# A change to a kernel

A Trainium2 kernel in raw Bass. Each change is traced through the code before it is run; then its result is given, and at the end why.

## The inputs

The reference program's inputs, by name, type and shape:

~~~text
L0_attn_x: float32 [4, 512, 128]
L0_attn_Wq: float32 [128, 128]
L0_attn_Wk: float32 [128, 128]
L0_attn_Wv: float32 [128, 128]
L0_attn_Wo: float32 [128, 128]
L0_ffn_Wqkv: float32 [6, 128, 3072]
L0_ffn_q_scale: float32 [6, 64]
L0_ffn_k_scale: float32 [6, 64]
L0_ffn_Wo: float32 [6, 1024, 128]
L0_ffn_ln_g: float32 [6, 128]
L0_ffn_ln_b: float32 [6, 128]
L0_ffn_W1: float32 [6, 128, 682]
L0_ffn_b1: float32 [6, 682]
L0_ffn_W2: float32 [6, 341, 128]
L0_ffn_b2: float32 [6, 128]
~~~

## The kernel

This version passes the check below. Parts that the changes do not touch are left out, as marked.

~~~python
import numpy as np
import concourse.bass as bass
from concourse import mybir
from contextlib import ExitStack
F32 = mybir.dt.float32
F16 = mybir.dt.float16
BF16 = mybir.dt.bfloat16
ALU = mybir.AluOpType
ACT = mybir.ActivationFunctionType
AX = mybir.AxisListType
P = 128
DIM = 128
BATCHES, SEQ = 4, 512
TOKENS = BATCHES * SEQ
DEPTH = 6
HEADS, DH, WIN = 16, 64, 32
INNER = HEADS * DH
PAIRS = HEADS // 2
TILES = SEQ // P
WPT = P // WIN
KEYS = 2 * WIN
CH = 512
HPC = CH // DH
# ... lines 24 to 26 left out
HID = int(DIM * 4 * 2 / 3)
FCH = [(0, 128), (128, 128), (256, HID - 256)]
LN_EPS = 1e-5
GH, GD = 16, 8
HPG = 4
GROUPS = GH // HPG
SIG_EPS = 1e-6
LAYER_TILES = BATCHES * TILES
TILE_LEAD, BATCH_LEAD, LAYER_LEAD = 4, 4, 1
TR_LEAD = 2
def tile_done(T, j=0, per=1):
    return (T + TILE_LEAD) * per + (j + 1)
def batch_done(B, j=0, per=1):
    return (B + BATCH_LEAD) * per + (j + 1)
def layer_done(L, j=0, per=1):
    return (L + LAYER_LEAD) * per + (j + 1)
def build(nc, x_in, gWq, gWk, gWv, gWo, Wqkv, q_scale, k_scale, Wo, ln_g, ln_b, W1, b1, W2, b2,
          rope_in, ident_in, mask_in, slot_in, sel_in, out):
    ctx = ExitStack()
    with ctx:
# ... lines 47 to 49 left out
        identb = sb("identb", [P, P], BF16)
        maskf = sb("maskf", [P, 2, KEYS])
        maskb = sb("maskb", [P, 2, KEYS], BF16)
        mean_w = sb("mean_w", [P, P])
        ones_w = sb("ones_w", [P, P])
# ... lines 55 to 59 left out
        xs = sb("xs", [P, BATCHES, SEQ])
# ... lines 61 to 63 left out
        wo_sb = sb("wo_sb", [P, PAIRS, DIM])
        w1_sb = sb("w1_sb", [P, 2 * HID])
        w2_sb = sb("w2_sb", [P, 3, DIM])
        b1_sb = sb("b1_sb", [P, 2, 3])
        vec = sb("vec", [P, 3])
# ... lines 69 to 81 left out
        qT = sb("qT", [P, 2, PAIRS, P])
        kT = sb("kT", [P, 2, PAIRS, WIN + P])
# ... lines 84 to 90 left out
        oT = sb("oT", [P, PAIRS, SEQ])
        f_in = sb("f_in", [P, SEQ])
        xc = sb("xc", [P, SEQ])
        sqd = sb("sqd", [P, SEQ])
        veps = sb("veps", [P, TILES])
        rstd = sb("rstd", [P, TILES])
        diag = sb("diag", [P, TILES, P])
        xn = sb("xn", [P, SEQ])
        xg = sb("xg", [P, SEQ])
        gel = sb("gel", [P, 2, SEQ])
        hid = sb("hid", [P, 3, SEQ])
        ps = [ctx.enter_context(nc.psum_tensor(f"ps{i}", [P, 512], F32)) for i in range(8)]
        proj, tr, sc, ov = ps[0:2], ps[2:4], ps[4:6], ps[6:8]
# ... lines 104 to 108 left out
        def tsem(name, per):
            s = sem(name)
            tile_sems[name] = (s, per * TILE_LEAD)
            return s
# ... lines 113 to 116 left out
        def lsem(name, credit):
            s = sem(name)
            tile_sems[name] = (s, credit)
            return s
# ... lines 121 to 127 stand in the diff
        act_sq = tsem("act_sq", 4)
        act_v = tsem("act_v", 4)
        act_tr = lsem("act_tr", TR_LEAD)
        act_exp = tsem("act_exp", 1)
        dve_n2 = tsem("dve_n2", 4)
        dve_rot = tsem("dve_rot", 4)
        dve_qkn = tsem("dve_qkn", 4)
        dve_max = tsem("dve_max", 2)
        dve_sub = tsem("dve_sub", 2)
# ... lines 137 to 141 left out
        pool_carry = tsem("pool_carry", 1)
        act_in = bsem("act_in", 2)
        dve_in = bsem("dve_in", 2)
        pe_wo = bsem("pe_wo")
        dve_x1 = bsem("dve_x1")
        act_fin = bsem("act_fin", 2)
        pe_mean = bsem("pe_mean")
        dve_xc = bsem("dve_xc")
        act_sqd = bsem("act_sqd")
        pe_var = bsem("pe_var")
        dve_veps = bsem("dve_veps")
# ... lines 153 to 155 left out
        dve_xn = bsem("dve_xn")
        act_xg = bsem("act_xg")
        pe_gate = bsem("pe_gate", 3)
        pe_up = bsem("pe_up", 3)
        act_gelu = bsem("act_gelu", 3)
        dve_hid = bsem("dve_hid", 3)
        pe_w2 = bsem("pe_w2")
# ... lines 163 to 168 stand in the diff
        dve_tab = lsem("dve_tab", TILES)
        passed = {}
        def wait_apart(eng, semaphore, value):
            eng.wait_ge(semaphore, value)
            eng.sem_inc(passed[eng], 1)
# ... lines 174 to 231 left out
        def norm_block(add_half, normed):
            base = Norm.n
            Norm.n += BATCHES
            with nc.Block() as block:
# ... lines 236 to 273 left out
                def _(pe):
                    for b in range(BATCHES):
# ... lines 276 to 279 left out
                        for i in range(TILES):
                            last = pe.matmul(proj[1][:, i:i + 1], sqd[:, i * P:(i + 1) * P], mean_w[:, 0:1],
# ... lines 282 to 286 left out
        def stack(half):
            L0 = half * DEPTH
            def dma_block(sp):
                with sp.Fori(0, DEPTH) as l:
                    L = l + L0
                    sp.wait_ge(dve_wlo, layer_done(L - 1, 5, 6))
                    sp.dma_start(w_stage[:, :], Wqkv[bass.ds(l, 1), :, :].rearrange("a p n -> p (a n)")).then_inc(w_loaded, 16)
                    sp.wait_ge(dve_tab, layer_done(L - 1, TILES - 1, TILES))
                    for i, src in enumerate((q_scale, k_scale)):
                        row = src[bass.ds(l, 1), :]
                        hd = DH // 2
# ... lines 298 to 305 stand in the diff
                        for k in range(2):
                            sp.dma_start(b1_sb[0:n, k, f:f + 1],
# ... lines 308 to 321 stand in the diff
                            last = pe.transpose(tr[c % 2][:, i * P:(i + 1) * P], qkn[:, p, c, i * P:(i + 1) * P], ident[:, :])
                        last.then_inc(pe_tqk, 1)
                def three_pass(dst, cols, wcols):
                    pe.matmul(dst, in_hi[:, cols], wcols(w_hi), start=True, stop=False)
                    pe.matmul(dst, in_hi[:, cols], wcols(w_lo), start=False, stop=False)
                    return pe.matmul(dst, in_lo[:, cols], wcols(w_hi), start=False, stop=True)
                def a_qk(T, s, c, free):
                    for sm, v in free:
# ... lines 330 to 343 stand in the diff
                        for par in range(2):
# ... lines 345 to 367 stand in the diff
                    for g in range(2):
                        tr_fill(n + g)
                        for i in range(4):
# ... lines 371 to 377 stand in the diff
                    r = slice(par * KEYS, (par + 1) * KEYS)
                    for pair in range(PAIRS):
                        for w in range(WPT):
                            last = pe.matmul(ov[par][w * WIN:(w + 1) * WIN, pair * DH:(pair + 1) * DH],
                                             pT[r, pair, w * WIN:(w + 1) * WIN], vw[r, p, w, pair * DH:(pair + 1) * DH],
                                             start=True, stop=True, skip_group_check=True)
                    last.then_inc(pe_pv, 1)
                def tout(T, n):
                    pe.wait_ge(dve_on, tile_done(T, 1, 2))
                    for g in range(2):
                        tr_fill(n + g)
                        for i in range(4):
# ... lines 390 to 495 stand in the diff
                    T_batch[0] = B
                    T = B * TILES
                    n = n_half if first else n_half + (B - L0 * BATCHES) * 32 - 10
                    for s in range(4):
                        n = step(L, new_layer and s == 0, (B - 1, prev_layer), T + s, s, n, True,
                                 not first or s >= 1, not first or s >= 2, not first)
# ... lines 502 to 504 left out
                with pe.Fori(1, DEPTH) as l:
                    L = l + L0
                    body(L, L * BATCHES, True, False, L - 1)
                    with pe.Fori(1, BATCHES) as b:
                        body(L, L * BATCHES + b, False, False, L)
                n = n_half + 8 * DEPTH * LAYER_TILES - 10
                L = L0 + DEPTH - 1
                Te = (L + 1) * LAYER_TILES
# ... lines 513 to 534 stand in the diff
                        if c == 2:
                            act.wait_ge(pool_carry, tile_done(T - 1))
                        dst = qT[:, p, g:g + 4, :] if c < 2 else kT[:, p, g:g + 4, WIN:WIN + P]
                        act.activation(dst, src, ACT.Copy).then_inc(act_tr, 1)
                def exps(T, p):
# ... lines 540 to 548 stand in the diff
                    act.wait_ge(pe_wo, batch_done(B - 1))
                    for g in range(2):
                        act.wait_ge(pe_to, tile_done(T, g, 2))
                        act.activation(oT[:, 4 * g:4 * g + 4, s * P:(s + 1) * P],
                                       tr[g][:, :].rearrange("p (n t) -> p n t", n=4), ACT.Copy).then_inc(act_tr, 1)
                def store_prob(T):
                    act.wait_ge(pe_pv, tile_done(T - 1, 1, 2))
                    for g in range(2):
                        act.wait_ge(pe_tp, tile_done(T, g, 2))
                        act.activation(pT[:, 4 * g:4 * g + 4, :],
                                       tr[g][:, :].rearrange("p (n t) -> p n t", n=4), ACT.Copy).then_inc(act_tr, 1)
                def f_input(B, xb):
                    act.wait_ge(dve_x1, batch_done(B))
                    act.wait_ge(dve_xc, batch_done(B - 1))
                    h = DIM // 2
                    act.activation(f_in[0:h, :], xs[0:h, xb, :], ACT.Copy).then_inc(act_fin, 1)
                    act.activation(f_in[h:DIM, 1:SEQ], xs[h:DIM, xb, 0:SEQ - 1], ACT.Copy).then_inc(act_fin, 1)
                def f_square(B):
# ... lines 567 to 573 stand in the diff
                def f_gelu(B):
# ... lines 575 to 613 stand in the diff
                        for c in range(6):
                            act.activation(w_hi[:, c * CH:(c + 1) * CH], w_stage[:, c * CH:(c + 1) * CH], ACT.Copy,
                                           scale=W_SCALE).then_inc(act_whi, 1)
# ... lines 617 to 638 stand in the diff
                    return ap.unsqueeze(2).broadcast_to([P, HPC, n])
                def rotary(T, s, c):
                    k = 0 if c < 2 else 2
                    hd = DH // 2
                    b = c % 2
                    dve.wait_ge(act_sq, tile_done(T, c, 4))
# ... lines 645 to 655 left out
                    dve.tensor_tensor(a2[:, :, hd:DH], src[:, :, 0:hd], sin[:, :, hd:DH], ALU.mult).then_inc(dve_rot, 1)
                def normalise(T, s, c):
                    dve.wait_ge(pool_add, tile_done(T, c, 4))
                    dve.wait_ge(pool_r, tile_done(T, 2 * c + 1, 8))
                    if c == 0:
                        dve.wait_ge(pe_tqk, tile_done(T - 2, 3, 4))
# ... lines 662 to 672 stand in the diff
                        dve.wait_ge(dve_max, tile_done(T, par, 2))
                        dve.tensor_tensor(prob[:, p, :, par, :], src, bc(smax[:, par, :], KEYS), ALU.subtract).then_inc(dve_sub, 1)
                def sums(T, p):
                    dve.wait_ge(act_exp, tile_done(T))
                    dve.wait_ge(dve_rs, tile_done(T - 2))
                    dve.tensor_reduce(psumr[:, p, :], prob[:, p, :, :, :].rearrange("q n a k -> q (n a) k"),
                                      axis=AX.X, op=ALU.add).then_inc(dve_sum, 1)
                    dve.wait_ge(dve_sum, tile_done(T))
                    dve.wait_ge(dve_on, tile_done(T - 2, 1, 2))
                    dve.reciprocal(rsum[:, p, :], psumr[:, p, :]).then_inc(dve_rs, 1)
                def out_norm(T, p):
                    dve.wait_ge(dve_rs, tile_done(T))
                    dve.wait_ge(pe_to, tile_done(T - 1, 1, 2))
                    for par in range(2):
                        dve.wait_ge(pe_pv, tile_done(T, par, 2))
                        dve.tensor_tensor(on[:, :, par, :], ov[par][:, :].rearrange("q (n d) -> q n d", d=DH),
                                          bc(rsum[:, p, :].rearrange("q (n a) -> q n a", a=2)[:, :, par], DH),
# ... lines 690 to 704 stand in the diff
                    dve.tensor_tensor(diag[:, :, :], ident[:, :].unsqueeze(1).broadcast_to([P, TILES, P]),
                                      rstd[:, :].unsqueeze(2).broadcast_to([P, TILES, P]), ALU.mult).then_inc(dve_diag, 1)
# ... lines 707 to 761 stand in the diff
                        for c in range(6):
                            dve.wait_ge(act_whi, layer_done(L, c, 6))
                            dve.scalar_tensor_tensor(w_lo[:, c * CH:(c + 1) * CH], w_stage[:, c * CH:(c + 1) * CH], W_SCALE,
                                                     w_hi[:, c * CH:(c + 1) * CH], ALU.mult, ALU.subtract).then_inc(dve_wlo, 1)
                    split_in(B, xb)
                    if new_layer:
                        dve.wait_ge(t_loaded, (L + 1) * (16 * T_DMAS))
# ... lines 769 to 777 left out
                with dve.Fori(1, DEPTH) as l:
                    L = l + L0
# ... lines 780 to 783 left out
                Te = (B + 1) * TILES
# ... lines 785 to 793 left out
            def pool_program(pool):
                passed[pool] = passed_pool
                def chunk(T, c):
                    b = c % 2
                    pool.wait_ge(dve_n2, tile_done(T, c, 4))
                    wait_apart(pool, pool_r, tile_done(T - 1, 2 * c + 1, 8))
                    pool.tensor_scalar(n2f[:, c, :], n2[:, c, :], NORM_FLOOR, None, ALU.max).then_inc(pool_r, 1)
                    pool.wait_ge(pool_r, tile_done(T, 2 * c, 8))
                    pool.wait_ge(dve_qkn, tile_done(T - 1, c, 4))
                    pool.tensor_tensor(rn[:, c, :], n2f[:, c, :], half_neg[:, :], ALU.pow).then_inc(pool_r, 1)
                    pool.wait_ge(dve_rot, tile_done(T, c, 4))
# ... lines 805 to 811 stand in the diff
                        pool.tensor_copy(kT[:, p, :, 0:WIN], kT[:, 1 - p, :, P:P + WIN]).then_inc(pool_carry, 1)
                def f_rstd(B):
                    pool.wait_ge(dve_veps, batch_done(B))
                    pool.wait_ge(dve_diag, batch_done(B - 1))
                    pool.tensor_tensor(rstd[:, :], veps[:, :], half_neg[:, 0:TILES], ALU.pow).then_inc(pool_rstd, 1)
                def body(B, first):
                    T0 = B * TILES
                    for s in range(4):
                        T = T0 + s
                        chunk(T, 0)
                        chunk(T, 1)
                        if s:
                            fills = n_half + 4 if first and s == 1 else n_half + (B - L0 * BATCHES) * 32 + (8 * s - 10 + 4)
# ... lines 825 to 833 stand in the diff
                    body(i + L0 * BATCHES, False)
                f_rstd((L0 + DEPTH) * BATCHES - 1)
# ... lines 836 to 1013 left out
    for sc, mul in ((scale, 8.0), (1.0 / scale, 1.0)):
# ... lines 1015 to 1022 left out
    first = inner.copy()
# ... lines 1024 to 1056 left out
~~~

## The check

Each version is built for the chip and then run in the instruction-level simulator with its race detector on. The run must end, and the outputs must be finite and agree with the reference within bounds. A version can fail by a data race, a semaphore race, a deadlock, NaN or inf, wrong values, a read of memory that it has not written, or a refusal by the build. The simulator fills memory that was never written with NaN and refuses most reads of bytes that still belong to an earlier tile.

## Change 1, to the kernel above

~~~diff
--- before.py
+++ after.py
@@ -121,7 +121,7 @@
         pe_qk = tsem("pe_qk", 4)
         pe_v = tsem("pe_v", 4)
         pe_tqk = tsem("pe_tqk", 4)
-        pe_s = tsem("pe_s", 1)
+        pe_s = tsem("pe_s", 2)
         pe_tp = tsem("pe_tp", 2)
         pe_pv = tsem("pe_pv", 2)
         pe_to = tsem("pe_to", 2)
@@ -163,6 +163,7 @@
         dve_x2 = bsem("dve_x2")
         w_loaded = lsem("w_loaded", 16)
         f_loaded = lsem("f_loaded", 0)
+        wo_loaded = lsem("wo_loaded", 0)
         t_loaded = lsem("t_loaded", 0)
         act_whi = lsem("act_whi", 6)
         dve_wlo = lsem("dve_wlo", 6)
@@ -298,8 +299,9 @@
                         sp.dma_start(qks[:, 2 * i, :], row.broadcast_to([P, DH])).then_inc(t_loaded, 16)
                         sp.dma_start(qks[:, 2 * i + 1, 0:hd], row[:, hd:DH].broadcast_to([P, hd])).then_inc(t_loaded, 16)
                         sp.dma_start(qks[:, 2 * i + 1, hd:DH], row[:, 0:hd].broadcast_to([P, hd])).then_inc(t_loaded, 16)
+                    sp.wait_ge(pe_wo, batch_done(BATCHES * L - 1))
+                    sp.dma_start(wo_sb[:, :, :], Wo[bass.ds(l, 1), :, :].rearrange("a (c p) n -> p (a c) n", p=P)).then_inc(wo_loaded, 16)
                     sp.wait_ge(dve_x2, batch_done(BATCHES * L - 1))
-                    sp.dma_start(wo_sb[:, :, :], Wo[bass.ds(l, 1), :, :].rearrange("a (c p) n -> p (a c) n", p=P)).then_inc(f_loaded, 16)
                     sp.dma_start(w1_sb[:, :], W1[bass.ds(l, 1), :, :].rearrange("a p n -> p (a n)")).then_inc(f_loaded, 16)
                     for f, (o, n) in enumerate(FCH):
                         sp.dma_start(w2_sb[0:n, f, :], W2[bass.ds(l, 1), o:o + n, :].rearrange("a p n -> p (a n)")).then_inc(f_loaded, 16)
@@ -308,14 +310,14 @@
                                          b1[bass.ds(l, 1), k * HID + o:k * HID + o + n].rearrange("a p -> p a")).then_inc(f_loaded, 16)
                     for i, src in enumerate((ln_g, ln_b, b2)):
                         sp.dma_start(vec[:, i:i + 1], src[bass.ds(l, 1), :].rearrange("a p -> p a")).then_inc(f_loaded, 16)
-            F_DMAS = 2 + 3 * len(FCH) + 3
+            F_DMAS = 1 + 3 * len(FCH) + 3
             T_DMAS = 6
             def pe_program(pe):
                 passed[pe] = passed_pe
                 def tr_fill(n):
                     pe.wait_ge(act_tr, n + (TR_LEAD - 1))
-                def tqk(T, p, n):
-                    for c in range(4):
+                def tqk(T, p, cs, n):
+                    for c in cs:
                         tr_fill(n + c)
                         pe.wait_ge(dve_qkn, tile_done(T, c, 4))
                         for i in range(4):
@@ -330,14 +332,10 @@
                         pe.wait_ge(sm, v)
                     cols = slice(WIN + s * P, WIN + (s + 1) * P)
                     three_pass(proj[c % 2][:, :], cols, lambda w: w[:, c * CH:(c + 1) * CH]).then_inc(pe_qk, 1)
-                def values(T, s, free0, free1):
-                    for j in range(WPT):
-                        if j == 0:
-                            for sm, v in free0:
-                                pe.wait_ge(sm, v)
-                        elif j == 1:
-                            for sm, v in free1:
-                                pe.wait_ge(sm, v)
+                def values(T, s, windows):
+                    for j in windows:
+                        if j < 2:
+                            pe.wait_ge(act_sq, tile_done(T, j + 2, 4))
                         else:
                             pe.wait_ge(act_v, tile_done(T, j - 2, 4))
                         cols = slice(WIN * (WPT * s + j), WIN * (WPT * s + j) + KEYS)
@@ -345,23 +343,24 @@
                             last = three_pass(proj[j % 2][par * KEYS:(par + 1) * KEYS, :], cols,
                                               lambda w: w[:, 2 * INNER:].rearrange("p (n a d) -> p n a d", a=2, d=DH)[:, :, par, :])
                         last.then_inc(pe_v, 1)
-                def scores(T, s, n):
+                def scores(T, s, par, n, free):
                     p = s % 2
-                    pe.wait_ge(dve_sub, tile_done(T - 1, 1, 2))
-                    pe.wait_ge(act_tr, n + TR_LEAD)
-                    pe.wait_ge(pool_carry, tile_done(T))
-                    for par in range(2):
-                        pe.matmul(sc[par][:, :], identb[:, :],
-                                  maskb[:, 1 if s == 0 else 0, :].unsqueeze(1).broadcast_to([P, HPC, KEYS]),
-                                  start=True, stop=False, skip_group_check=True)
+                    for sm, v in free:
+                        pe.wait_ge(sm, v)
+                    pe.wait_ge(dve_sub, tile_done(T - 1, par, 2))
+                    if par == 0:
+                        pe.wait_ge(act_tr, n + TR_LEAD)
+                        pe.wait_ge(pool_carry, tile_done(T))
+                    pe.matmul(sc[par][:, :], identb[:, :],
+                              maskb[:, 1 if s == 0 else 0, :].unsqueeze(1).broadcast_to([P, HPC, KEYS]),
+                              start=True, stop=False, skip_group_check=True)
+                    r = slice(par * DH, (par + 1) * DH)
                     for pair in range(PAIRS):
-                        for par in range(2):
-                            r = slice(par * DH, (par + 1) * DH)
-                            for w in range(WPT):
-                                last = pe.matmul(sc[par][w * WIN:(w + 1) * WIN, pair * KEYS:(pair + 1) * KEYS],
-                                                 qT[r, p, pair, w * WIN:(w + 1) * WIN],
-                                                 kT[r, p, pair, w * WIN:w * WIN + KEYS],
-                                                 start=False, stop=True, skip_group_check=True)
+                        for w in range(WPT):
+                            last = pe.matmul(sc[par][w * WIN:(w + 1) * WIN, pair * KEYS:(pair + 1) * KEYS],
+                                             qT[r, p, pair, w * WIN:(w + 1) * WIN],
+                                             kT[r, p, pair, w * WIN:w * WIN + KEYS],
+                                             start=False, stop=True, skip_group_check=True)
                     last.then_inc(pe_s, 1)
                 def tprob(T, p, n):
                     pe.wait_ge(act_exp, tile_done(T))
@@ -371,7 +370,9 @@
                             last = pe.transpose(tr[g][:, i * P:(i + 1) * P],
                                                 prob[:, p, 4 * g + i, :, :].rearrange("q a k -> q (a k)"), ident[:, :])
                         last.then_inc(pe_tp, 1)
-                def outputs(T, p, par, n):
+                def outputs(T, p, par, n, free):
+                    for sm, v in free:
+                        pe.wait_ge(sm, v)
                     pe.wait_ge(dve_on, tile_done(T - 1, par, 2))
                     pe.wait_ge(act_tr, n + TR_LEAD)
                     wait_apart(pe, act_v, tile_done(T, WPT - 1, 4))
@@ -390,106 +391,111 @@
                             last = pe.transpose(tr[g][:, i * P:(i + 1) * P],
                                                 on[:, 4 * g + i, :, :].rearrange("q a d -> q (a d)"), ident[:, :])
                         last.then_inc(pe_to, 1)
-                def f_wo(B, free, n):
+                def f_wo(B, n):
                     b, L = B
-                    pe.wait_ge(f_loaded, (L + 1) * (16 * F_DMAS))
-                    for sm, v in free:
-                        pe.wait_ge(sm, v)
+                    pe.wait_ge(wo_loaded, (L + 1) * 16)
                     pe.wait_ge(act_tr, n)
                     for c in range(PAIRS):
-                        last = pe.matmul(proj[0][:, :], wo_sb[:, c, :], oT[:, c, :], start=c == 0, stop=c == PAIRS - 1)
+                        last = pe.matmul(ov[0][:, :], wo_sb[:, c, :], oT[:, c, :], start=c == 0, stop=c == PAIRS - 1)
                     last.then_inc(pe_wo, 1)
-                def f_mean(B, free):
-                    for sm, v in free:
-                        pe.wait_ge(sm, v)
+                def f_mean(B, T):
+                    pe.wait_ge(dve_sub, tile_done(T, 0, 2))
                     pe.wait_ge(act_fin, batch_done(B, 1, 2))
-                    pe.matmul(proj[0][:, :], mean_w[:, :], f_in[:, :], start=True, stop=True).then_inc(pe_mean, 1)
-                def f_var(B, free):
-                    for sm, v in free:
-                        pe.wait_ge(sm, v)
+                    pe.matmul(sc[0][:, :], mean_w[:, :], f_in[:, :], start=True, stop=True).then_inc(pe_mean, 1)
+                def f_var(B, T):
+                    pe.wait_ge(dve_sub, tile_done(T, 1, 2))
                     pe.wait_ge(act_sqd, batch_done(B))
                     for i in range(TILES):
-                        last = pe.matmul(proj[1][:, i:i + 1], sqd[:, i * P:(i + 1) * P], mean_w[:, 0:1], start=True, stop=True)
+                        last = pe.matmul(sc[1][:, i:i + 1], sqd[:, i * P:(i + 1) * P], mean_w[:, 0:1], start=True, stop=True)
                     last.then_inc(pe_var, 1)
-                def f_rep(B, free):
-                    for sm, v in free:
-                        pe.wait_ge(sm, v)
+                def f_rep(B):
                     pe.wait_ge(dve_diag, batch_done(B))
-                    pe.matmul(proj[0][:, :], ones_w[:, :], diag[:, :, :].rearrange("p t c -> p (t c)"),
+                    pe.matmul(ov[0][:, :], ones_w[:, :], diag[:, :, :].rearrange("p t c -> p (t c)"),
                               start=True, stop=True).then_inc(pe_rep, 1)
-                def f_hid(B, free):
-                    for sm, v in free:
-                        pe.wait_ge(sm, v)
+                def f_hid(B, L, T):
+                    pe.wait_ge(f_loaded, (L + 1) * (16 * F_DMAS))
                     pe.wait_ge(act_xg, batch_done(B))
                     for f, (o, n) in enumerate(FCH):
-                        if f:
-                            pe.wait_ge(act_gelu, batch_done(B, f - 1, 3))
-                        pe.matmul(proj[0][0:n, :], w1_sb[:, HID + o:HID + o + n], xg[:, :], start=True, stop=True).then_inc(pe_gate, 1)
-                        if f:
-                            pe.wait_ge(dve_hid, batch_done(B, f - 1, 3))
-                        pe.matmul(proj[1][0:n, :], w1_sb[:, o:o + n], xg[:, :], start=True, stop=True).then_inc(pe_up, 1)
-                def f_w2(B, free):
-                    for sm, v in free:
-                        pe.wait_ge(sm, v)
+                        banks = sc if f == 1 else ov
+                        if f == 1:
+                            pe.wait_ge(dve_sub, tile_done(T, 1, 2))
+                        if f == 2:
+                            pe.wait_ge(act_gelu, batch_done(B, 0, 3))
+                        pe.matmul(banks[0][0:n, :], w1_sb[:, HID + o:HID + o + n], xg[:, :], start=True, stop=True).then_inc(pe_gate, 1)
+                        if f == 2:
+                            pe.wait_ge(dve_hid, batch_done(B, 0, 3))
+                        pe.matmul(banks[1][0:n, :], w1_sb[:, o:o + n], xg[:, :], start=True, stop=True).then_inc(pe_up, 1)
+                def f_w2(B):
                     pe.wait_ge(dve_hid, batch_done(B, 2, 3))
                     for f, (o, n) in enumerate(FCH):
-                        last = pe.matmul(proj[1][:, :], w2_sb[0:n, f, :], hid[0:n, f, :], start=f == 0, stop=f == 2)
+                        last = pe.matmul(sc[0][:, :], w2_sb[0:n, f, :], hid[0:n, f, :], start=f == 0, stop=f == 2)
                     last.then_inc(pe_w2, 1)
                 def step(L, new_layer, B, T, s, n, has_a, has1, has2, ff):
                     p1 = (s - 1) % 2
-                    n_prob = n
-                    late = []
+                    free_s0 = free_s1 = free_o0 = ()
+                    if ff and s == 0:
+                        free_s0 = [(dve_x2, batch_done(B[0] - 1))]
                     if ff and s == 2:
-                        late = [(dve_x1, batch_done(B[0]))]
+                        free_o0 = [(dve_x1, batch_done(B[0]))]
+                        free_s0 = [(dve_xc, batch_done(B[0]))]
+                        free_s1 = [(dve_veps, batch_done(B[0]))]
                     if ff and s == 3:
-                        late = [(dve_xn, batch_done(B[0]))]
-                    if has_a:
-                        if s == 0:
-                            pe.wait_ge(dve_in, batch_done(T_batch[0], 1, 2))
-                        for c in range(2):
+                        free_o0 = [(dve_xn, batch_done(B[0]))]
+                    def a(c):
+                        if has_a:
+                            if s == 0 and c == 0:
+                                pe.wait_ge(dve_in, batch_done(T_batch[0], 1, 2))
                             if new_layer:
                                 pe.wait_ge(dve_wlo, layer_done(L, c, 6))
-                            a_qk(T, s, c, [(act_v, tile_done(T - 1, 2 + c, 4))] + (late if c == 0 else []))
+                            a_qk(T, s, c, [(act_v, tile_done(T - 1, 2 + c, 4))] if c < 2 else [(act_sq, tile_done(T, c - 2, 4))])
+                    def tq(cs):
+                        if has1:
+                            tqk(T - 1, p1, cs, n)
+                    def pv(par):
+                        if has2:
+                            outputs(T - 2, s % 2, par, n, free_o0 if par == 0 else ())
+                    def sco(par):
+                        if has1:
+                            scores(T - 1, (s - 1) % 4, par, n + 4, free_s0 if par == 0 else free_s1)
+                    def val(js):
+                        if has_a:
+                            if new_layer:
+                                pe.wait_ge(dve_wlo, layer_done(L, 5, 6))
+                            values(T, s, js)
+                    if s == 0:
+                        tq((0, 1, 2, 3)); pv(0); a(0); a(1); sco(0); a(2); a(3); pv(1); sco(1)
+                    elif s == 2:
+                        a(0); a(1); tq((0, 1)); a(2); tq((2, 3)); a(3)
+                        if ff:
+                            f_mean(B[0], T - 2)
+                        pv(0); val((0,)); pv(1); val((1,))
+                        if ff:
+                            f_var(B[0], T - 2)
+                        sco(0); sco(1)
+                    else:
+                        a(0); a(1); tq((0, 1)); a(2); tq((2, 3)); a(3); pv(0); sco(0)
+                        val((0, 1)); pv(1); sco(1)
+                    if s == 0:
+                        val((0, 1, 2, 3))
+                    else:
+                        val((2, 3))
+                    m = n + (4 if has1 else 0)
+                    if has2:
+                        tout(T - 2, m)
+                        m = m + 2
+                        oT_stored = m + TR_LEAD
+                    if ff and s == 3:
+                        f_hid(B[0], B[1], T - 1)
                     if has1:
-                        tqk(T - 1, p1, n)
-                        n = n + 4
-                    if has_a:
-                        for c in range(2, 4):
-                            if new_layer:
-                                pe.wait_ge(dve_wlo, layer_done(L, c, 6))
-                            a_qk(T, s, c, [(act_sq, tile_done(T, c - 2, 4))])
-                    if has1:
-                        scores(T - 1, (s - 1) % 4, n)
-                    late = [[], []]
+                        tprob(T - 1, p1, m)
+                        m = m + 2
+                    if ff and s == 1:
+                        f_wo(B, oT_stored)
                     if ff and s == 2:
-                        f_mean(B[0], [(act_sq, tile_done(T, 2, 4))])
-                        late[0] = [(dve_xc, batch_done(B[0]))]
+                        f_rep(B[0])
                     if ff and s == 3:
-                        f_hid(B[0], [(act_sq, tile_done(T, 3, 4))])
-                        late = [[(act_gelu, batch_done(B[0], 2, 3))], [(dve_hid, batch_done(B[0], 2, 3))]]
-                    if has2:
-                        outputs(T - 2, s % 2, 0, n_prob)
-                        outputs(T - 2, s % 2, 1, n_prob)
-                    if ff and s == 2:
-                        f_var(B[0], [(act_sq, tile_done(T, 3, 4))])
-                        late[1] = [(dve_veps, batch_done(B[0]))]
-                    if has_a:
-                        if new_layer:
-                            pe.wait_ge(dve_wlo, layer_done(L, 5, 6))
-                        values(T, s, [(act_sq, tile_done(T, 2, 4))] + late[0], [(act_sq, tile_done(T, 3, 4))] + late[1])
-                    if has2:
-                        tout(T - 2, n)
-                        n = n + 2
-                    if has1:
-                        tprob(T - 1, p1, n)
-                        n = n + 2
-                    if ff and s == 1:
-                        f_wo(B, [(act_v, tile_done(T, 2, 4))], n - 2 + TR_LEAD)
-                    if ff and s == 2:
-                        f_rep(B[0], [(act_v, tile_done(T, 2, 4))])
-                    if ff and s == 3:
-                        f_w2(B[0], [(act_v, tile_done(T, 3, 4))])
-                    return n
+                        f_w2(B[0])
+                    return m
                 T_batch = [None]
                 n_half = half * (8 * DEPTH * LAYER_TILES)
                 def body(L, B, new_layer, first, prev_layer):
@@ -513,22 +519,24 @@
                 B = ((L + 1) * BATCHES - 1, L)
                 n = step(L, False, B, Te, 4, n, False, True, True, False)
                 n = step(L, False, B, Te + 1, 5, n, False, False, True, False)
-                f_wo(B, [(act_v, tile_done(Te - 1, 2, 4))], n + TR_LEAD)
-                f_mean(B[0], [(dve_x1, batch_done(B[0]))])
-                f_var(B[0], [(act_v, tile_done(Te - 1, 3, 4))])
-                f_rep(B[0], [(dve_xc, batch_done(B[0]))])
-                f_hid(B[0], [(dve_xn, batch_done(B[0])), (dve_veps, batch_done(B[0]))])
-                f_w2(B[0], [(dve_hid, batch_done(B[0], 2, 3))])
+                f_wo(B, n + TR_LEAD)
+                f_mean(B[0], Te - 1)
+                f_var(B[0], Te - 1)
+                pe.wait_ge(dve_x1, batch_done(B[0]))
+                f_rep(B[0])
+                pe.wait_ge(dve_xn, batch_done(B[0]))
+                f_hid(B[0], L, Te - 1)
+                f_w2(B[0])
             def act_program(act):
                 def squares(T, c):
                     act.wait_ge(pe_qk, tile_done(T, c, 4))
                     act.wait_ge(dve_rot, tile_done(T - 1, c, 4))
                     act.activation(raw[:, c, :], proj[c % 2][:, :], ACT.Copy)
                     act.activation(sq[:, c, :], proj[c % 2][:, :], ACT.Square).then_inc(act_sq, 1)
-                def store_qk(T, s):
+                def store_qk(T, s, cs):
                     p = s % 2
-                    act.wait_ge(pe_s, tile_done(T - 2))
-                    for c in range(4):
+                    act.wait_ge(pe_s, tile_done(T - 2, 1, 2))
+                    for c in cs:
                         act.wait_ge(pe_tqk, tile_done(T, c, 4))
                         src = tr[c % 2][:, :].rearrange("p (n t) -> p n t", n=4)
                         g = 4 * (c % 2)
@@ -540,9 +548,9 @@
                     act.wait_ge(dve_sub, tile_done(T, 1, 2))
                     v = prob[:, p, :, :, :].rearrange("q n a k -> q (n a k)")
                     act.activation(v, v, ACT.Exp).then_inc(act_exp, 1)
-                def store_v(T, p):
+                def store_v(T, p, windows):
                     act.wait_ge(pe_pv, tile_done(T - 2, 1, 2))
-                    for j in range(WPT):
+                    for j in windows:
                         act.wait_ge(pe_v, tile_done(T, j, 4))
                         act.activation(vw[:, p, j, :], proj[j % 2][:, :], ACT.Copy, scale=1.0 / W_SCALE).then_inc(act_v, 1)
                 def store_out(T, B, s):
@@ -567,7 +575,8 @@
                     act.wait_ge(dve_xc, batch_done(B))
                     act.wait_ge(pe_var, batch_done(B - 1))
                     act.activation(sqd[:, :], xc[:, :], ACT.Square).then_inc(act_sqd, 1)
-                def f_affine(B):
+                def f_affine(B, L):
+                    act.wait_ge(f_loaded, (L + 1) * (16 * F_DMAS))
                     act.wait_ge(dve_xn, batch_done(B))
                     act.wait_ge(pe_up, batch_done(B - 1, 2, 3))
                     act.activation(xg[:, :], xn[:, :], ACT.Identity, bias=vec[:, 1:2], scale=vec[:, 0:1]).then_inc(act_xg, 1)
@@ -575,39 +584,50 @@
                     for f, (o, n) in enumerate(FCH):
                         act.wait_ge(pe_gate, batch_done(B, f, 3))
                         act.wait_ge(dve_hid, batch_done(B, f - 2, 3))
-                        act.activation(gel[0:n, f % 2, :], proj[0][0:n, :], ACT.Gelu, bias=b1_sb[0:n, 1, f:f + 1]).then_inc(act_gelu, 1)
+                        act.activation(gel[0:n, f % 2, :], (sc if f == 1 else ov)[0][0:n, :], ACT.Gelu, bias=b1_sb[0:n, 1, f:f + 1]).then_inc(act_gelu, 1)
                 def split_in(B, xb):
                     act.wait_ge(dve_x2, batch_done(B - BATCHES))
                     act.wait_ge(pe_v, tile_done(B * TILES - 1, 3, 4))
                     h = DIM // 2
                     act.activation(in_hi[0:h, WIN:], xs[0:h, xb, :], ACT.Copy).then_inc(act_in, 1)
                     act.activation(in_hi[h:DIM, WIN + 1:], xs[h:DIM, xb, 0:SEQ - 1], ACT.Copy).then_inc(act_in, 1)
-                def step(T, s, has_a, has1, has2, ff, B, xb, Bo=None):
-                    if has_a:
+                def step(T, s, has_a, has1, has2, ff, B, xb, Bo, Lf):
+                    if has_a and s:
                         squares(T, 0)
+                    if ff and s == 2:
+                        f_input(B, xb)
+                    if has_a and s:
                         squares(T, 1)
                     if has1:
-                        store_qk(T - 1, (s - 1) % 4)
+                        store_qk(T - 1, (s - 1) % 4, (0, 1))
+                    if has_a and s:
+                        squares(T, 2)
+                    if has1:
+                        store_qk(T - 1, (s - 1) % 4, (2, 3))
+                    if has_a:
+                        if s == 0:
+                            squares(T, 0)
+                            squares(T, 1)
+                            squares(T, 2)
+                        squares(T, 3)
+                    if ff and s == 2:
+                        f_square(B)
                     if ff and s == 3:
-                        f_affine(B)
+                        f_affine(B, Lf)
                     if has_a:
-                        squares(T, 2)
-                        squares(T, 3)
+                        store_v(T, s % 2, (0, 1))
+                        store_v(T, s % 2, (2,))
+                    if has1:
+                        exps(T - 1, (s - 1) % 2)
+                    if has_a:
+                        store_v(T, s % 2, (3,))
+                    if has2:
+                        store_out(T - 2, Bo, (s - 2) % 4)
                     if ff and s == 3:
                         f_gelu(B)
                     if has1:
-                        exps(T - 1, (s - 1) % 2)
-                    if ff and s == 2:
-                        f_square(B)
-                    if has_a:
-                        store_v(T, s % 2)
-                    if has2:
-                        store_out(T - 2, Bo, (s - 2) % 4)
-                    if has1:
                         store_prob(T - 1)
-                    if ff and s == 1:
-                        f_input(B, xb)
-                def body(L, B, xb, new_layer, first, prev_xb):
+                def body(L, B, xb, new_layer, first, prev_xb, Lf):
                     if new_layer:
                         act.wait_ge(w_loaded, (L + 2) * 16)
                         act.wait_ge(pe_v, tile_done(B * TILES - 1, 3, 4))
@@ -617,22 +637,22 @@
                     split_in(B, xb)
                     for s in range(4):
                         step(B * TILES + s, s, True, not first or s >= 1, not first or s >= 2, not first, B - 1, prev_xb,
-                             B - 1 if s < 2 else B)
-                body(L0, L0 * BATCHES, 0, True, True, None)
+                             B - 1 if s < 2 else B, Lf)
+                body(L0, L0 * BATCHES, 0, True, True, None, None)
                 with act.Fori(1, BATCHES) as b:
-                    body(L0, b + L0 * BATCHES, bass.ds(b, 1), False, False, bass.ds(b - 1, 1))
+                    body(L0, b + L0 * BATCHES, bass.ds(b, 1), False, False, bass.ds(b - 1, 1), L0)
                 with act.Fori(1, DEPTH) as l:
                     L = l + L0
-                    body(L, L * BATCHES, 0, True, False, BATCHES - 1)
+                    body(L, L * BATCHES, 0, True, False, BATCHES - 1, L - 1)
                     with act.Fori(1, BATCHES) as b:
-                        body(L, L * BATCHES + b, bass.ds(b, 1), False, False, bass.ds(b - 1, 1))
+                        body(L, L * BATCHES + b, bass.ds(b, 1), False, False, bass.ds(b - 1, 1), L)
                 B = (L0 + DEPTH) * BATCHES - 1
                 Te = (B + 1) * TILES
-                step(Te, 4, False, True, True, False, B, BATCHES - 1, B)
-                step(Te + 1, 5, False, False, True, False, B, BATCHES - 1, B)
+                step(Te, 4, False, True, True, False, B, BATCHES - 1, B, None)
+                step(Te + 1, 5, False, False, True, False, B, BATCHES - 1, B, None)
                 f_input(B, BATCHES - 1)
                 f_square(B)
-                f_affine(B)
+                f_affine(B, L0 + DEPTH - 1)
                 f_gelu(B)
             def dve_program(dve):
                 def bc(ap, n):
@@ -662,11 +682,11 @@
                     dve.tensor_tensor(qkn[:, s % 2, c, :].rearrange("p (h d) -> p h d", d=DH),
                                       rot[:, c, :].rearrange("p (h d) -> p h d", d=DH), bc(rn[:, c, :], DH),
                                       ALU.mult).then_inc(dve_qkn, 1)
-                def shift_max(T, p):
-                    dve.wait_ge(pe_s, tile_done(T))
+                def shift_max(T, p, par):
+                    dve.wait_ge(pe_s, tile_done(T, par, 2))
                     dve.wait_ge(pe_tp, tile_done(T - 2, 1, 2))
                     dve.wait_ge(dve_sum, tile_done(T - 2))
-                    for par in range(2):
+                    if True:
                         src = sc[par][:, :].rearrange("q (n k) -> q n k", k=KEYS)
                         dve.wait_ge(dve_sub, tile_done(T - 1, par, 2))
                         dve.tensor_reduce(smax[:, par, :], src, axis=AX.X, op=ALU.max).then_inc(dve_max, 1)
@@ -690,15 +710,15 @@
                                           ALU.mult).then_inc(dve_on, 1)
                 def f_resid1(B, xb):
                     dve.wait_ge(pe_wo, batch_done(B))
-                    dve.tensor_tensor(xs[:, xb, :], xs[:, xb, :], proj[0][:, :], ALU.add).then_inc(dve_x1, 1)
+                    dve.tensor_tensor(xs[:, xb, :], xs[:, xb, :], ov[0][:, :], ALU.add).then_inc(dve_x1, 1)
                 def f_centre(B):
                     dve.wait_ge(pe_mean, batch_done(B))
                     dve.wait_ge(dve_xn, batch_done(B - 1))
-                    dve.tensor_tensor(xc[:, :], f_in[:, :], proj[0][:, :], ALU.subtract).then_inc(dve_xc, 1)
+                    dve.tensor_tensor(xc[:, :], f_in[:, :], sc[0][:, :], ALU.subtract).then_inc(dve_xc, 1)
                 def f_veps(B):
                     dve.wait_ge(pe_var, batch_done(B))
                     dve.wait_ge(pool_rstd, batch_done(B - 1))
-                    dve.tensor_scalar(veps[:, :], proj[1][:, 0:TILES], LN_EPS, None, ALU.add).then_inc(dve_veps, 1)
+                    dve.tensor_scalar(veps[:, :], sc[1][:, 0:TILES], LN_EPS, None, ALU.add).then_inc(dve_veps, 1)
                 def f_diag(B):
                     dve.wait_ge(pool_rstd, batch_done(B))
                     dve.wait_ge(pe_rep, batch_done(B - 1))
@@ -707,55 +727,56 @@
                 def f_scale(B):
                     dve.wait_ge(pe_rep, batch_done(B))
                     dve.wait_ge(act_xg, batch_done(B - 1))
-                    dve.tensor_tensor(xn[:, :], xc[:, :], proj[0][:, :], ALU.mult).then_inc(dve_xn, 1)
+                    dve.tensor_tensor(xn[:, :], xc[:, :], ov[0][:, :], ALU.mult).then_inc(dve_xn, 1)
                 def f_gated(B):
                     dve.wait_ge(pe_w2, batch_done(B - 1))
                     for f, (o, n) in enumerate(FCH):
                         dve.wait_ge(pe_up, batch_done(B, f, 3))
                         dve.wait_ge(act_gelu, batch_done(B, f, 3))
-                        dve.scalar_tensor_tensor(hid[0:n, f, :], proj[1][0:n, :], b1_sb[0:n, 0, f:f + 1], gel[0:n, f % 2, :],
+                        dve.scalar_tensor_tensor(hid[0:n, f, :], (sc if f == 1 else ov)[1][0:n, :], b1_sb[0:n, 0, f:f + 1], gel[0:n, f % 2, :],
                                                  ALU.add, ALU.mult).then_inc(dve_hid, 1)
                 def f_resid2(B, xb):
                     dve.wait_ge(pe_w2, batch_done(B))
                     dve.wait_ge(act_fin, batch_done(B, 1, 2))
-                    dve.scalar_tensor_tensor(xs[:, xb, :], proj[1][:, :], vec[:, 2:3], xs[:, xb, :], ALU.add, ALU.add).then_inc(dve_x2, 1)
+                    dve.scalar_tensor_tensor(xs[:, xb, :], sc[0][:, :], vec[:, 2:3], xs[:, xb, :], ALU.add, ALU.add).then_inc(dve_x2, 1)
                 def split_in(B, xb):
                     h = DIM // 2
                     dve.wait_ge(act_in, batch_done(B, 1, 2))
                     dve.tensor_tensor(in_lo[0:h, WIN:], xs[0:h, xb, :], in_hi[0:h, WIN:], ALU.subtract).then_inc(dve_in, 1)
                     dve.tensor_tensor(in_lo[h:DIM, WIN + 1:], xs[h:DIM, xb, 0:SEQ - 1], in_hi[h:DIM, WIN + 1:], ALU.subtract).then_inc(dve_in, 1)
                 def step(T, s, has_a, has1, has2, ff, B, xb):
+                    if ff and s == 2:
+                        f_resid1(B, xb)
                     if ff and s == 3:
                         f_scale(B)
                     if has_a:
                         rotary(T, s, 0)
                         rotary(T, s, 1)
-                        normalise(T, s, 0)
-                    if has1:
-                        shift_max(T - 1, (s - 1) % 2)
                     if ff and s == 2:
                         f_centre(B)
+                    if has_a:
+                        rotary(T, s, 2)
+                        normalise(T, s, 0)
+                    if ff and s == 2:
+                        f_veps(B)
+                    if has1:
+                        shift_max(T - 1, (s - 1) % 2, 0)
+                    if has_a:
+                        rotary(T, s, 3)
+                        normalise(T, s, 1)
+                        normalise(T, s, 2)
+                    if ff and s == 2:
+                        f_diag(B)
+                    if has1:
+                        shift_max(T - 1, (s - 1) % 2, 1)
+                    if has2:
+                        out_norm(T - 2, s % 2)
+                    if has_a:
+                        normalise(T, s, 3)
+                    if has1:
+                        sums(T - 1, (s - 1) % 2)
                     if ff and s == 3:
                         f_gated(B)
-                    if has_a:
-                        normalise(T, s, 1)
-                        rotary(T, s, 2)
-                        rotary(T, s, 3)
-                    if has2:
-                        out_norm(T - 2, s % 2)
-                    if ff and s == 2:
-                        f_veps(B)
-                    if has_a:
-                        normalise(T, s, 2)
-                    if has1:
-                        sums(T - 1, (s - 1) % 2)
-                    if has_a:
-                        normalise(T, s, 3)
-                    if ff and s == 1:
-                        f_resid1(B, xb)
-                    if ff and s == 2:
-                        f_diag(B)
-                    if ff and s == 3:
                         f_resid2(B, xb)
                 def body(L, B, xb, new_layer, first, prev_xb):
                     if new_layer:
@@ -805,7 +826,7 @@
                     pool.tensor_tensor(rot[:, c, :], t1[:, b, :], t2[:, b, :], ALU.add).then_inc(pool_add, 1)
                 def carry(T, s):
                     p = s % 2
-                    wait_apart(pool, pe_s, tile_done(T - 2))
+                    wait_apart(pool, pe_s, tile_done(T - 2, 1, 2))
                     if s == 0:
                         pool.memset(kT[:, p, :, 0:WIN], 0.0).then_inc(pool_carry, 1)
                     else:
@@ -825,9 +846,9 @@
                             pool.wait_ge(act_tr, fills + TR_LEAD)
                         carry(T, s)
                         chunk(T, 2)
-                        chunk(T, 3)
                         if s == 2 and not first:
                             f_rstd(B - 1)
+                        chunk(T, 3)
                 n_half = half * (8 * DEPTH * LAYER_TILES)
                 body(L0 * BATCHES, True)
                 with pool.Fori(1, DEPTH * BATCHES) as i:
~~~

### Trace

1. Hunks in order.
- `pe_s` goes to two increments per tile, credit 8. New `wo_loaded`, credit 0.
- SP: the `wo_sb` load moves ahead of the `dve_x2` wait, behind `pe_wo`. `F_DMAS` is now 1+9+3.
- PE: `tqk`, `values` and `scores` are split. The f matmuls leave `proj` for `ov` and `sc`. `step` is reordered.
- ACT: `store_qk` and `store_v` are split, `f_affine` waits on `f_loaded`, gelu reads `ov`/`sc`, and `step` is reordered.
- DVE: `shift_max` runs per parity, f readers use the new banks, rotary 2 and 3 move earlier, and f_resid1 moves to s=2.
- Pool: `carry` waits for the second `pe_s`; `f_rstd` sits before chunk 3.

2. DMA counts. On `f_loaded` there are w1 (1), three groups of w2 plus two b1 (9), and three `vec` (3): 13, matching `F_DMAS`. `wo_loaded` gets 16 per layer and `f_wo` waits `(L + 1) * 16`. At l=0, half 0, the SP wait is `batch_done(-1)` = 4, the credit. Later the wait is for the last `f_wo` of the previous layer, the only reader of `wo_sb`. That reader runs in the next layer's batch 0, step 1, and needs the older load, so there is no cycle. One `wo` DMA is in flight per value, so no partial count can satisfy the wait.

3. Are `vec`, `b1_sb`, `w1_sb` read before they land? `f_affine` waits for `f_loaded` with Lf: L0 for the first layer's batches, L-1 at a new layer, L inside, L0+DEPTH-1 at the end. PE waits in `f_hid`. DVE reads `b1_sb` only after `pe_up` and `vec` after `pe_w2`. The next load waits for `dve_x2`, which follows all of them. Closed.

4. `pe_s` values. With T=-2, `tile_done(-2,1,2)` = 6; with T=-1 it is 8, the credit. `store_qk(T)` and `carry(T)` both wait for the second parity of T-2, after which PE's scores of T-2 read neither half of `qT`/`kT` slot p. `shift_max` waits for its own parity. Closed.

5. `act_tr` arithmetic. First batch: n=0, after s=0 0, after s=1 4+2=6, after s=2 14, after s=3 22 = 32-10. Pool's fills are 4 at s=1 and 16-10+4=10 at s=2, which is n+4. `scores` gets n+4 and waits for all four stores. `oT_stored` is n+6+2 at s=1: four qk stores and two outputs stores. ACT stores in the order qk, out, prob; PE fills in that order. Tail: step Te adds 8, step Te+1 adds 2, then `f_wo` waits n+2. Consistent.

6. Bank `ov[0]`. At s=1, `f_wo` follows `tout`, which waited `dve_on(T-2,1)`, so the last reader is done. `f_resid1` reads it, and at s=2 `pv(0)` waits `dve_x1`. `f_rep` at the end of s=2 again follows `tout`; `f_scale` reads it, and at s=3 `pv(0)` waits `dve_xn`. `f_hid` f=0 follows `tout`, covering `ov[1]` too. For f=2 the gate waits gelu 0 and the up matmul waits `dve_hid` 0. `f_w2` waits `dve_hid(B,2)`, which itself waited gelu 2, so the next s=0 `pv` calls are clear of both banks.

7. Bank `sc[0]`. `f_mean` at s=2 with T-2 waits `dve_sub(T-2,0)`; those scores were written in the step before. `sco(0)` then waits `dve_xc`. At s=3 f=1 waits `dve_sub(T-1,1)`, for scores of the same step. `f_w2` overwrites gate 1 only after `dve_hid` 2, behind gelu 1. `f_resid2` reads; at the next s=0 `free_s0` waits `dve_x2(B[0]-1)`. B[0] is the current batch minus one and step 3 of the body before handled current minus two: the same batch. Closed.

8. Bank `sc[1]`. `f_var` waits `dve_sub(T-2,1)`; `sco(1)` waits `dve_veps`. Up 1 is read before `dve_hid` 2, which PE has waited for. At the tail, `f_hid` has no explicit `dve_veps` wait: does anything order it? veps → `pool_rstd` → `dve_diag` → PE in `f_rep`. For `sc[0]`, `dve_xc` → `act_sqd` → PE. Closed by the chain.

9. `proj` is now only projections and values: a(0)/a(1) wait `act_v(T-1,2/3)`, a(2)/a(3) wait `act_sq(T,0/1)`, val 0/1 wait `act_sq(T,2/3)`, val 2/3 wait `act_v(T,0/1)`. All readers are covered.

10. Deadlock at s=2. PE: a0 a1 tq01 a2 tq23 a3 mean pv0 val0 pv1 val1 var sco0 sco1 val23 tout tprob rep. ACT: sq0 f_input sq1 store01 sq2 store23 sq3 f_square, then stores. f_input needs `dve_x1`, first on DVE. DVE stops at f_centre until f_mean, which needs a3 and `act_fin`; a3 needs sq1, ACT's own next item. f_var needs f_square, needing `dve_xc`; val1 needs sq3, ahead of f_square. f_veps comes before shift_max 0, and sco0 follows f_var. Pool: carry, chunk 2, rstd; DVE's f_diag follows normalise 2 and rotary 3, so rstd is reachable. No cycle.

11. s=3. ACT runs f_affine after sq3, needing `dve_xn`, DVE's first item. Gelu follows `store_out`, whose `tout` precedes `f_hid`. `tprob` follows `f_hid`, and `store_prob` follows gelu; exps precede both. DVE sums need `act_exp`, then f_gated. f_hid f=2 needs gelu 0 and hid 0, which need only f=0. Closed.

12. s=0 and s=1. At s=0 ACT stores all four qk before sq0, and PE issues all four tq first. sco0 needs those stores and the earlier `dve_x2`. a2 needs sq0, reached. Values come after pv1, as `store_v` requires. At s=1 val 0 and 1 precede pv1 but need no `act_v` of this tile, so `store_v` waiting for pv1 blocks nothing PE needs first.

13. Rotary 2 now precedes normalise 0, which used to put a `pool_add(T,0)` wait ahead of reusing half b=0 of `t1`/`t2`; the same holds for rotary 3 against normalise 1's `pool_add(T,1)`, since `rotary(T, s, 3)` now precedes `normalise(T, s, 1)`. Is reuse guarded within rotary? The deciding lines 645 to 655 are left out. The printed lines show no fault; this remains the uncertainty.

14. Splitting `scores`: each bank gets its own mask matmul with `start=True`, then `start=False` matmuls over its columns. The Trainium skill says a first matmul clears bits only in its own bank, so parity 1 cannot disturb parity 0 while DVE reads `sc[0]`; the banks differ, so there is no collision either.

15. `f_input` and the xs rows. `f_resid2` waits `act_fin(B,1)`. The next layer's `split_in` waits `dve_x2(B-BATCHES)`: for B=4L+3 this is 4L-1, finished in batch 4L, step 3. Closed.

16. Weighing. Every moved PSUM use has a wait or a chain, the counts agree and the four step orders have no cycle. The riskiest new access is `f_w2` and `f_resid2` on `sc[0]` across the batch edge, closed by `free_s0 = [(dve_x2, batch_done(B[0] - 1))]`. The residual risk is the unseen guard of step 13, which would show as a data race. The forecast is a pass.

Verdict before the run: it passes the check (chance of passing: 82 in 100).

### Result

The version failed with a data race.

~~~text
PsumBankConflict: PSUM bank conflict (core 0): PE WRITE(ps4) and the earlier DVE READ(ps4) both use PSUM bank 4, partitions 0-31, and nothing orders them: the earlier instruction is DVE instruction #3015 and engine PE is only synchronized with DVE instructions through #3014.
Prior Instruction I-8116 : DVE TensorScalarPtr wait:S[act_fin]>=R[DVE_tmp_8113] out=[dt.float32@xs_set:R[DVE_tmp_7866][[2048, 128], [1, 512]]] in=[dt.float32@ps4_set:[[512, 128], [1, 512]], dt.float32@vec_set+2:[[3, 128], [1, 1]], dt.float32@xs_set:R[DVE_tmp_7866][[2048, 128], [1, 512]]] op0=AluOpType.add reverse0=False op1=AluOpType.add reverse1=False apply_transpose=False is_tensor_scalar_addr=False is_scalar_tensor_tensor=True is_tensor_tensor_scan=False negate_second_output=False  update:S[dve_x2]++1
Current Instruction I-4648 :  PE Matmult wait:S[pool_carry]>=100 out=[dt.float32@ps4_set:[[512, 128], [1, 512]]] in=[dt.bfloat16@maskb_set:[[128, 128], [0, 8], [1, 64]], dt.bfloat16@identb_set:[[128, 128], [1, 128]]] start_tensor_calc=True stop_tensor_calc=False tile_size=(128, 128) tile_position=(0, 0) 
~~~

## Trying a fix

The DVE side is `f_resid2`, reading `sc[0]` (ps4) and raising `dve_x2`. The PE side is a mask matmul in `scores`. Its `pool_carry>=100` is `tile_done(95)`, the last tile of half 0, so it runs in the tail call `step(L, False, B, Te, 4, ...)`. Step 3 before it issued `f_w2` for batch 22. The change put that product in `sc[0]` and gave the `dve_x2` wait only to `ff and s == 0`; the tail has `ff` False and s 4. PE knows DVE through #3014, the last `dve_hid`, for which `f_w2` waited; #3015 follows it. The tail needs the same wait: its `B[0]` is 23, so `B[0] - 1` names batch 22. Step Te+1 issues no scores, and the other tail uses of `sc` and `ov` have waits or chains.

~~~diff
--- before.py
+++ after.py
@@ -434,5 +434,5 @@
                     p1 = (s - 1) % 2
                     free_s0 = free_s1 = free_o0 = ()
-                    if ff and s == 0:
+                    if (ff and s == 0) or s == 4:
                         free_s0 = [(dve_x2, batch_done(B[0] - 1))]
                     if ff and s == 2:
~~~

At s 4 `scores` now waits for `dve_x2` at 27, raised by the `f_resid2` that follows the already issued `f_w2`, so the read is ordered and no cycle arises. The next increment follows the tail's own `f_w2`, after this wait. Half 1 takes the same path with its own numbers. The run had reached tile 95, so the loop bodies look sound; the rest of the tail and the second half remain a modest risk. Chance of passing: 88 in 100.

The patched version passed the check.

The run confirms that the added wait removes the conflict and that no other fault shows in the rest of the tail or in the second half; the patched version was not run on a chip. The patch cures the fault and adds only the missing order. The overlap that it removes, of the tail's first scores with the residual add before them, was the race itself. The printed code shows no other scores call on `sc[0]` that lacks this order.

## Why change 1 failed

The deciding rule is the message's: two engines that use one PSUM bank and the same partitions need an order between them. The Trainium skill's PSUM page supports it. A chip could be harmed: the code allows the overwrite before or during the residual add, and that page says a TensorE write and a VectorE read on one bank and quadrant at the same time raise `PSUM_COLLISION` and mostly give the reader wrong data. Before the change `f_w2` wrote `proj[1]`, which scores never touch.

The trace in hindsight. Step 7 went wrong. It closed `sc[0]` with "at the next s=0 `free_s0` waits `dve_x2(B[0]-1)`", assuming that every step-3 `f_w2` is followed by a step with s=0 and `ff` True. Steps 5 and 8 both visited the tail, one for `act_tr` counts and the other for `f_hid`, yet neither ran `sco(0)` there.

Putting the printed arguments of the Te call into `if ff and s == 0` gives an empty `free_s0`. DVE's new order, `sums`, `f_gated`, `f_resid2`, then shows that no `dve_sub`, `dve_qkn` or `dve_on` wait covers the read. Step 16 named this very access as the riskiest and closed it with the same line, so its sentence "Every moved PSUM use has a wait or a chain" is false too: the tail's `sco(0)` had neither.

Step 9's claim about `proj` and the counts in steps 2, 4 and 5 hold on a recount. The doubt in step 13 was about `t1`/`t2`, which the message does not concern; the patched version keeps that order and passes.

To carry over. When a result moves to a PSUM bank that another pipeline stage reuses, and the guard depends on a step index or flag, evaluate that guard for each step call that can come next, the drain calls after the loops included.
